# A change to a kernel

A Trainium2 kernel in raw Bass. Each change is traced through the code before it is run; then its result is given, and at the end why.

## The inputs

The reference program's inputs, by name, type and shape:

~~~text
x: float32 [16, 56, 128]
ctx_768: float32 [16, 1500, 96]
L0_xattn_w_qkv: float32 [128, 384]
L0_xattn_b_qkv: float32 [384]
L0_xattn_w_so: float32 [128, 128]
L0_xattn_b_so: float32 [128]
L0_xattn_w_q: float32 [128, 128]
L0_xattn_b_q: float32 [128]
L0_xattn_w_k: float32 [96, 128]
L0_xattn_b_k: float32 [128]
L0_xattn_w_v: float32 [96, 128]
L0_xattn_b_v: float32 [128]
L0_xattn_w_co: float32 [128, 128]
L0_xattn_b_co: float32 [128]
L0_xattn_w1: float32 [128, 512]
L0_xattn_b1: float32 [512]
L0_xattn_w2: float32 [512, 512]
L0_xattn_b2: float32 [512]
L0_xattn_w3: float32 [512, 128]
L0_xattn_b3: float32 [128]
L0_xattn_ln_g: float32 [128]
L0_xattn_ln_b: float32 [128]
L1_xattn_Wq: float32 [128, 1024]
L1_xattn_Wk: float32 [96, 1024]
L1_xattn_Wv: float32 [96, 1024]
L1_xattn_Wo: float32 [1024, 128]
L1_xattn_bo: float32 [128]
L1_xattn_gamma: float32 [128]
L1_xattn_beta: float32 [128]
~~~

## The kernel

This version passes the check below. Parts that the changes do not touch are left out, as marked.

~~~python
from contextlib import ExitStack
import numpy as np
import concourse.bass as bass
from concourse import mybir
from concourse.alu_op_type import AluOpType as ALU
ACT = mybir.ActivationFunctionType
AX = mybir.AxisListType
F32 = mybir.dt.float32
F16 = mybir.dt.float16
BF16 = mybir.dt.bfloat16
B, SQ, D = 16, 56, 128
SK, DC = 1500, 96
# ... lines 13 to 16 left out
TOK = B * SQ
TP = 2 * SQ
NT = B // 2
HALF = TOK // 2
# ... lines 21 to 26 stand in the diff
GH = H // G
PAIRS = H // 2
SCALE0 = DH0 ** -0.5
SCALE1 = DH1 ** -0.5
QT = NQ // 128
MR = 2 * QT
# ... lines 33 to 47 left out
def wait_for(eng, sem, count):
    if isinstance(count, int) and count <= 0:
        return
    eng.wait_ge(sem, count)
# ... lines 52 to 54 left out
def over_pairs(eng, body, before=(), last=1):
    for i, par in before:
        body(i, par)
    for par in (0, 1):
        body(0, par)
    with eng.Fori(1, NT - last) as i:
        body(i, 0)
        body(i, 1)
    for i in range(NT - last, NT):
        body(i, 0)
        body(i, 1)
def inside(i, par, ahead):
    return not isinstance(i, int) or 0 <= 2 * i + par + ahead < B
def program(nc, table, x, ctx_768, w_qkv, b_qkv, w_so, b_so, w_q, b_q, w_k, b_k, w_v, b_v, w_co, b_co,
            w1, b1, w2, b2, w3, b3, ln_g, ln_b, Wq, Wk, Wv, Wo, bo, gamma, beta, out):
    with ExitStack() as ctx:
        def sb_in(stack, name, shape, dt=F32):
            return stack.enter_context(nc.sbuf_tensor(name, shape, dt))
        def sb(name, shape, dt=F32):
            return sb_in(ctx, name, shape, dt)
        def sem(name):
            return ctx.enter_context(nc.semaphore(name))
        PS = ctx.enter_context(nc.psum_tensor("PS", [128, 8, 512], F32))
        tab = sb("tab", [128, C_END])
        ident = tab[:, C_ID:C_M4]
# ... lines 80 to 100 left out
        wkv16 = sb("wkv16", [DC + 1, 2, 2, D], F16)
        Qall = sb("Qall", [D, TOK], F16)
        Qrest = sb("Qrest", [D, TOK], F16)
        Q16 = sb("Q16", [96, G, TOK], F16)
        Wqk = sb("Wqk", [D, H, DC])
        cross = ExitStack()
        NPB = 4
# ... lines 108 to 115 stand in the diff
        m_part = sb_in(cross, "m_part", [128, QT, NSP])
        mtop = sb_in(cross, "mtop", [128, QT])
        mhigh = sb_in(cross, "mhigh", [128, QT], F16)
        mneg = sb_in(cross, "mneg", [128, MR])
        Os = sb_in(cross, "Os", [128, 5 * SQ])
        rs = sb_in(cross, "rs", [SQ, 4, 4])
        an = sb_in(cross, "an", [TURN, 2, 4, 2, DH0])
# ... lines 123 to 132 stand in the diff
        m_link, m_ready, m_turned, m_laid = sem("m_link"), sem("m_ready"), sem("m_turned"), sem("m_laid")
        st_done, exp_done, pv_done = sem("st_done"), sem("exp_done"), sem("pv_done")
# ... lines 135 to 141 stand in the diff
        BESIDE = [range(min(2 * c, NPC), min(2 * c + 2, NPC)) for c in range(NC + LAG0)]
        first = ctx.enter_context(ExitStack())
        wqkv = sb_in(first, "wqkv", [D, 3 * D])
        bqk = sb_in(first, "bqk", [D, 2])
        SQT = sb_in(first, "SQT", [D, B, SQ])
        SKT = sb_in(first, "SKT", [D, B, SQ])
# ... lines 148 to 162 left out
        s_top, s_sm, s_exp, s_turned, s_pt = sem("s_top"), sem("s_sm"), sem("s_exp"), sem("s_turned"), sem("s_pt")
        s_pv, s_rsum, s_ao, s_aoT, s_att = sem("s_pv"), sem("s_rsum"), sem("s_ao"), sem("s_aoT"), sem("s_att")
# ... lines 165 to 183 stand in the diff
            sp.dma_start(k_halves[slot], KH[:, slot]).then_inc(k_out, 16)
            sp.wait_ge(k_out, n * 16 + 16)
            lay(0)
            for part in (1, 2):
                wait_for(sp, st_done, ((n - 2) * NC + (part + 1) * 4) * 2)
                lay(part)
        LOOP, BESIDE_Q, OPEN = range(3)
        def work_bank(banks, k, mode):
# ... lines 192 to 238 stand in the diff
            act.wait_ge(v_made, n * 3 + k + 1)
# ... lines 240 to 256 stand in the diff
            if k == 0:
                wait_for(act, k_out, (n - 1) * 16)
            nc.scalar.activation(KH[:, par, 0, k * SP:(k + 1) * SP], PS[:, bank, 0:SP], ACT.Identity, scale=1 / WS).then_inc(k_high, 1)
        def split_keys(dve, i, par, k, mode=LOOP):
            n, bank = i * 2 + par + 2, work_bank(K_BANK, k, mode)
            dve.wait_ge(k_high, n * 3 + k + 1)
            nc.vector.scalar_tensor_tensor(out=KH[:, par, 1, k * SP:(k + 1) * SP], in0=PS[:, bank, 0:SP], scalar=1 / WS,
                                           in1=KH[:, par, 0, k * SP:(k + 1) * SP], op0=ALU.mult, op1=ALU.subtract).then_inc(k_split, 1)
        def lay_queries(pool, i, par):
            nc.gpsimd.tensor_tensor(Qmx[:, par].rearrange("p (h q) -> p h q", h=H),
                                    Qall[:].rearrange("p (b q) -> p b q", b=B)[:, bass.ds(i * 2 + par + 2, 1), :].broadcast_to([D, H, SQ]),
# ... lines 268 to 276 left out
        with nc.Block() as block:
# ... lines 278 to 290 left out
            def _(pool):
# ... lines 292 to 295 left out
                nc.gpsimd.memset(Kst[96:96 + MR].bitcast(F32), TWO_ONES).then_inc(ones_set, 1)
# ... lines 297 to 301 left out
            def _(pe):
                pe.wait_ge(table_in, 16)
                pe.wait_ge(x_in, 16)
                for t in range(NT):
                    mm = pe.transpose(PS[:, t // 4, (t % 4) * TP:(t % 4 + 1) * TP], X[:, t, :], ident[0:TP, 0:TP])
# ... lines 307 to 309 left out
                for half in range(2):
# ... lines 311 to 314 left out
                    if half == 0:
                        for k in range(NSP):
                            turn_context(pe, -1, 0, k, mode=OPEN)
            @block.vector
# ... lines 319 to 324 stand in the diff
                    dve.wait_ge(x_turned, half + 1)
                    nc.vector.tensor_copy(T128[:, half * HALF:(half + 1) * HALF], PS[:, half, 0:HALF]).then_inc(x_kept, 1)
# ... lines 327 to 330 left out
                for half in range(2):
                    for at, (s, rows_of) in enumerate(((1, SKT), (0, SQT))):
                        dve.wait_ge(qk_made, 2 * half + at + 1)
                        nc.vector.tensor_scalar(rows_of[:, half * (B // 2):(half + 1) * (B // 2)].rearrange("p b q -> p (b q)"), PS[:, 2 * s + half, 0:HALF],
                                                bqk[:, s:s + 1], None, ALU.add).then_inc(qk_kept, 1)
                    if half == 0:
                        for k in range(NSP):
                            split_context(dve, -1, 0, k, mode=OPEN)
                dve.wait_ge(wkv_high, 1)
                nc.vector.scalar_tensor_tensor(out=wkv16[:, :, 1, :], in0=wkv[:], scalar=WS, in1=wkv16[:, :, 0, :],
                                               op0=ALU.mult, op1=ALU.subtract).then_inc(wkv_split, 1)
            @block.scalar
            def _(act):
                act.wait_ge(wkv_in, 64)
                nc.scalar.activation(wkv16[:, :, 0, :], wkv[:], ACT.Identity, scale=WS).then_inc(wkv_high, 1)
# ... lines 346 to 360 left out
        with nc.Block() as block:
# ... lines 362 to 399 left out
            def _(act):
                def stage(t, slot):
                    nc.scalar.copy(Qp[:, slot, :, 0:SQ], SQT[:, bass.ds(t * 2, 2), :]).then_inc(s_staged, 1)
                    nc.scalar.copy(Xd[:, slot], spread(T128[:].rearrange("p (b q) -> p b q", b=B)[:, bass.ds(t * 2, 2), :], 2, 2)).then_inc(s_staged, 1)
                def step(t, slot):
# ... lines 405 to 412 left out
                    if there(t, -1):
                        for half in range(2):
                            act.wait_ge(s_turned, t * 2 - 1 + half)
                            nc.scalar.copy(PT[:, 4 * half:4 * half + 4].rearrange("p b c -> p (b c)"), PS[0:TP, 4 + half, :]).then_inc(s_pt, 1)
# ... lines 417 to 425 left out
            def _(pe):
                def own_values(t, slot):
# ... lines 428 to 431 left out
                    for j in range(2):
                        mm = pe.matmul(PS[0:TP, 7, j * D:(j + 1) * D], Xd[:, slot, j], wqkv[:, 2 * D:3 * D], start=True, stop=True)
# ... lines 434 to 440 stand in the diff
                    other = 1 - slot
                    if there(t, 0):
                        for j in range(2):
                            for half in range(2):
                                rows_of = slice(64 * half, 64 * half + 64)
                                mm = pe.matmul(PS[64 * j:64 * j + 64, 2 * slot + half, 0:HALF], Qp[rows_of, slot, j, :],
                                               Kbd[rows_of, slot, j], start=True, stop=True)
                            mm.then_inc(s_scores, 1)
                    if isinstance(t, int) and t == 0:
                        first_keys()
                    if isinstance(t, int) and t == 1:
                        pe.wait_ge(k_split, NSP)
                    if there(t, -2):
                        pe.wait_ge(s_ao, t - 1)
                        pe.transpose(PS[:, SB, 256:384], ao[:].rearrange("p a b c -> p (a b c)"), ident).then_inc(s_aoT, 1)
# ... lines 456 to 478 left out
            def _(dve):
                def step(t, slot):
                    if there(t, 0):
# ... lines 482 to 492 left out
                        nc.vector.tensor_tensor(Sm[:, slot].rearrange("p (a h k) -> p a h k", a=2, h=8), sc,
                                                spread(top[:, slot].rearrange("p (a h) -> p a h", a=2), 3, SQ),
                                                ALU.subtract).then_inc(s_sm, 1)
                    if isinstance(t, int) and t == 0:
                        for k in range(NSP):
                            split_keys(dve, -1, 0, k, mode=OPEN)
# ... lines 499 to 509 left out
        beyond = ExitStack()
# ... lines 511 to 516 stand in the diff
                if t % 4 == 3:
                    mm.then_inc(done, 1)
        def turn_normed(pe, tile_ready, done, base=0):
            for t in range(NT):
                pe.wait_ge(tile_ready, base + t + 1)
                mm = pe.transpose(PS[:, t // 4, (t % 4) * TP:(t % 4 + 1) * TP], normed[:, t, :], ident[0:TP, 0:TP])
# ... lines 523 to 528 left out
        def add_and_sum(dve, link, tag, made):
            for half in range(2):
                dve.wait_ge(made, half + 1)
                tiles = range(4 * half, 4 * half + 4)
                at = slice(tiles[0], tiles[-1] + 1)
                nc.vector.tensor_tensor(work[:, at], PS[0:TP, half, :].rearrange("p (t d) -> p t d", d=D), X[:, at], ALU.add).then_inc(link, 1)
# ... lines 535 to 547 left out
        def norm_tiles(dve, src, tile_ready):
            for t in range(NT):
                nc.vector.tensor_scalar(normed[:, t, :], src[:, t, :], mean_var[:, t, 0:1], spreads[:, 2, t:t + 1],
                                        ALU.subtract, ALU.mult).then_inc(tile_ready, 1)
# ... lines 552 to 554 left out
        def keep_turned_dve(dve, turned, kept, gain):
            dve.wait_ge(turned, 1)
            nc.vector.tensor_scalar(T128[:, 0:HALF], PS[:, 0, 0:HALF], gains[:, gain:gain + 1], gains[:, gain + 1:gain + 2],
                                    ALU.mult, ALU.add).then_inc(kept, 1)
        def keep_turned_act(act, turned, kept, gain):
            act.wait_ge(turned, 2)
# ... lines 561 to 571 left out
        with nc.Block() as block:
            @block.sync
            def _(sp):
                sp.wait_ge(a_high, 1)
                for block_row in range(2):
                    for g in range(G):
                        sp.dma_start(Q16[32 * block_row:32 * block_row + 32, g, :], Qall[32 * g:32 * g + 32, :]).then_inc(q_in, 16)
                sp.wait_ge(a_low, 1)
                for g in range(G):
# ... lines 581 to 586 stand in the diff
            def _(pe):
                project_tiles(pe, att, wso[:], a_proj)
# ... lines 589 to 596 left out
                for k in range(NSP):
                    turn_context(pe, -1, 1, k, mode=BESIDE_Q)
            @block.vector
            def _(dve):
# ... lines 601 to 605 left out
                nc.vector.scalar_tensor_tensor(out=Qrest[:].rearrange("p (h c) -> p h c", h=2), in0=PS[:, 6:8, 0:HALF], scalar=bq[:, 0:1],
                                               in1=Qall[:].rearrange("p (h c) -> p h c", h=2), op0=ALU.add, op1=ALU.subtract).then_inc(a_low, 1)
                for k in range(NSP):
                    split_context(dve, -1, 1, k, mode=BESIDE_Q)
            @block.scalar
            def _(act):
# ... lines 612 to 617 left out
                for k in range(NSP):
                    keep_context(act, -1, 1, k, mode=BESIDE_Q)
        with nc.Block() as block:
            @block.sync
            def _(sp):
# ... lines 623 to 628 stand in the diff
                over_pairs(sp, body, before=((-1, 1),), last=2)
                sp.wait_ge(c_out, 32 * B)
            @block.gpsimd
            def _(pool):
                def body(i, par):
                    b = i * 2 + par
                    if inside(i, par, 1):
                        slot, n = (par + 1) % 2, b + 1
                        wait_for(pool, st_done, b * NC * 2)
                        if isinstance(i, int) and i < 0:
                            pool.wait_ge(q_in, 16 * 3 * G)
                        wait_for(pool, m_laid, b + 1)
                        for g in range(G):
                            q = nc.gpsimd.tensor_tensor(
                                Qst[0:96, slot, g].rearrange("p (j q) -> p j q", j=GH),
                                Q16[:, g, :].rearrange("p (b q) -> p b q", b=B)[:, bass.ds(n, 1), :].broadcast_to([96, GH, SQ]),
                                spread(tab[0:96, C_M4:C_MM], 2, SQ), ALU.mult)
                        q.then_inc(q_laid, 1)
# ... lines 647 to 652 stand in the diff
            def _(pe):
                def scores_t(i, par, c):
                    n = i * 2 + par
                    if c == 0:
                        for part in range(NSP):
                            pe.wait_ge(kst_in[part], n * 48 + 48)
                        pe.wait_ge(q_laid, n + 1)
                        pe.wait_ge(m_laid, n + 1)
                    for half in range(2):
                        u = 2 * c + half
                        wait_for(pe, exp_done, n * 2 * NC + u - 2)
                        for g in (2 * half, 2 * half + 1):
                            mm = pe.matmul(PS[0:KC, u % 3, (g % 2) * 224:(g % 2 + 1) * 224],
                                           Kst[:, par, g, c * KC:(c + 1) * KC], Qst[:, par, g, :], start=True, stop=True)
                        mm.then_inc(st_done, 1)
                def values(i, par, c):
                    n = i * 2 + par
                    pe.wait_ge(exp_done, (n * NC + c) * 2 + 2)
                    if c == 0:
                        pe.wait_ge(v_kept, n * 3 + 3)
# ... lines 673 to 678 left out
                def score_piece(i, par, k):
                    slot, n = (par + 1) % 2, i * 2 + par + 1
                    t, part = PIECES[k]
                    if k == 0:
                        pe.wait_ge(qmx_laid, n + 1)
                    if t == 0:
                        pe.wait_ge(k_high, n * 3 + part + 1)
                    wait_for(pe, s_reduced, n * NPC + k - 1)
                    pe.matmul(PS[:, 6 + k % 2, 0:SP], Qmx[:, slot, t * 128:(t + 1) * 128],
                              KH[:, slot, 0, part * SP:(part + 1) * SP], start=True, stop=True).then_inc(s_filled, 1)
# ... lines 689 to 695 left out
                def turn_attention(n):
                    pe.wait_ge(an_ready, n + 1)
                    pe.transpose(PS[:, WB, 0:TURN], an[:].rearrange("p a b c d -> p (a b c d)"), ident[0:TURN, 0:TURN]).then_inc(an_turned, 1)
                def turn_maximum(i, par):
                    n = i * 2 + par + 1
                    pe.wait_ge(m_ready, n + 1)
                    pe.matmul(PS[96:96 + MR, MB, 0:128], mneg[:], ident, start=True, stop=True).then_inc(m_turned, 1)
                def body(i, par):
                    b = i * 2 + par
                    has_b, has_1, has_2, has_old = inside(i, par, 0), inside(i, par, 1), inside(i, par, 2), inside(i, par, -1)
                    at_start = not has_b
                    for c in range(NC + LAG0):
# ... lines 708 to 711 left out
                            score_piece(i, par, k)
# ... lines 713 to 720 stand in the diff
                            turn_output(b - 1, b * 3 + 8 if has_2 else None)
                        if has_1 and not at_start and c in V_AT:
# ... lines 723 to 729 left out
                over_pairs(pe, body, before=((-1, 1),))
                turn_output(B - 1, None)
                turn_attention(B - 1)
            @block.scalar
            def _(act):
                def keep_output(n):
                    act.wait_ge(pv_done, n * NC + NC)
                    nc.scalar.copy(Os[:, 0:4 * SQ], PS[:, OB, 0:4 * SQ]).then_inc(o_kept, 1)
                def keep_attention(n):
                    act.wait_ge(an_turned, n + 1)
                    nc.scalar.copy(att[:].rearrange("p (b q) -> p b q", b=B)[:, bass.ds(n, 1), :],
                                   PS[:, WB, 0:SQ].unsqueeze(1)).then_inc(att_kept, 1)
                def body(i, par):
                    b = i * 2 + par
                    has_b, has_1, has_2, has_old = inside(i, par, 0), inside(i, par, 1), inside(i, par, 2), inside(i, par, -1)
                    at_start = not has_b
                    if has_b and has_old:
                        keep_output(b - 1)
                    for c in range(NC + LAG0):
                        for half in range(2) if has_b and c < NC else ():
                            u = 2 * c + half
                            act.wait_ge(st_done, b * 2 * NC + u + 1)
                            if half == 0:
# ... lines 753 to 760 stand in the diff
                            keep_attention(b - 1)
                        if has_1 and not at_start and c in V_AT:
                            keep_values(act, i, par, V_AT[c])
                over_pairs(act, body, before=((-1, 1),))
                keep_output(B - 1)
                keep_attention(B - 1)
            @block.vector
            def _(dve):
                def reduce_piece(i, par, k):
# ... lines 770 to 773 left out
                    t, part = PIECES[k]
                    nc.vector.tensor_reduce(m_part[:, t, part:part + 1], PS[:, 6 + k % 2, 0:SP], AX.X, ALU.max).then_inc(s_reduced, 1)
                def normalise(n):
                    dve.wait_ge(o_turned, n + 1)
                    w = PS[0:SQ, WB, :].rearrange("p (k t c) -> p k t c", k=4, t=4)
# ... lines 779 to 785 left out
                def body(i, par):
                    b = i * 2 + par
                    has_b, has_1, has_2, has_old = inside(i, par, 0), inside(i, par, 1), inside(i, par, 2), inside(i, par, -1)
                    at_start = not has_b
                    for c in range(NC):
# ... lines 791 to 798 stand in the diff
                            normalise(b - 1)
                        for k in pieces[1:]:
                            reduce_piece(i, par, k)
                    if has_1:
# ... lines 803 to 810 left out
                        nc.vector.tensor_tensor(mneg[:, QT:], mhigh[:], mtop[:], ALU.subtract).then_inc(m_ready, 1)
                        dve.wait_ge(m_turned, n + 1)
                        nc.vector.tensor_tensor(Qst[96:96 + MR, slot].rearrange("p g c -> p (g c)").rearrange("p (t q) -> p t q", t=QT),
                                                spread(PS[96:96 + MR, MB, 0:128], 1, QT),
                                                spread(tab[96:96 + MR, C_MM:C_M16], 2, 128), ALU.mult).then_inc(m_laid, 1)
                over_pairs(dve, body, before=((-1, 1),))
                normalise(B - 1)
        beyond.close()
        cross.close()
        late = ExitStack()
# ... lines 821 to 828 stand in the diff
        n_ones, n_cx = sem("n_ones"), [sem("n_cx0"), sem("n_cx1")]
        n_in = [[sem("n_high0"), sem("n_high1")], [sem("n_low0"), sem("n_low1")]]
        n_st, n_fill, n_red, n_mlink = sem("n_st"), sem("n_fill"), sem("n_red"), sem("n_mlink")
        O1, W1, S1 = 4, 6, (3, 7)
        PIECES1 = [(t, part) for part in range(NSP) for t in range(QT)]
        def load_halves(sp, i, par, half, queries_made=None, ahead=False):
            slot, n = (par + 1) % 2, i * 2 + par + 1
            keys, queries = ((cTh, Qh), (cTl, Ql))[half]
# ... lines 837 to 843 stand in the diff
        def score_piece1(pe, i, par, k):
            slot, n = (par + 1) % 2, i * 2 + par + 1
            t, part = PIECES1[k]
# ... lines 847 to 853 stand in the diff
            dve.wait_ge(n_fill, (b + 1) * 21 + k + 1)
            if k == 0:
                wait_for(dve, n_mlink, (b + 1) * 3)
            t, part = PIECES1[k]
            nc.vector.tensor_reduce(m21[:, t, part:part + 1], PS[:, S1[k % 2], 0:SP], AX.X, ALU.max).then_inc(n_red, 1)
        Wvo16 = sb_in(late, "Wvo16", [DC, 2, H, D], F16)
# ... lines 860 to 884 left out
        with nc.Block() as block:
# ... lines 886 to 897 left out
            def _(pool):
                nc.gpsimd.memset(cTh[96:96 + MR].bitcast(F32), TWO_ONES).then_inc(n_ones, 1)
# ... lines 900 to 906 left out
                nc.gpsimd.tensor_tensor(Wvo16[:, 1], Wvo, Wvo16[:, 0], ALU.subtract).then_inc(wvo_split, 1)
            @block.tensor
            def _(pe):
# ... lines 910 to 945 left out
                for h in range(H):
                    at = 64 * (h % 2)
# ... lines 948 to 952 left out
                for h in range(H):
                    at = 64 * (h % 2)
# ... lines 955 to 970 left out
            def _(act):
                for made, kept, out_, bank, rows_in in ((wqT_made, wqT_kept, WqT, 2, D), (wkT_made, wkT_kept, WkT, 4, DC), (wvT_made, wvT_kept, WvT, 6, DC)):
                    act.wait_ge(made, 1)
                    nc.scalar.copy(out_[:].rearrange("p (a b) c -> p a (b c)", a=2), PS[:, bank:bank + 2, 0:4 * rows_in]).then_inc(kept, 1)
# ... lines 975 to 1001 left out
            def _(dve):
# ... lines 1003 to 1009 left out
                for t in range(NT):
                    nc.vector.scalar_tensor_tensor(out=work[:, t, :], in0=work[:, t, :], scalar=mean_var[:, t, 0:1], in1=rows[:, R_G, :],
                                                   op0=ALU.subtract, op1=ALU.mult).then_inc(d_link, 1)
# ... lines 1013 to 1021 left out
                for n in range(2 * H):
                    dve.wait_ge(g_high, n + 1)
                    half, h = divmod(n, H)
                    at = slice(8 * half, 8 * half + 8)
                    nc.vector.tensor_tensor(QK[:, 1, at, h, :], PS[0:DC, QK_BANKS[n % 6], 0:HALF].rearrange("p (b q) -> p b q", b=8),
                                            QK[:, 0, at, h, :], ALU.subtract).then_inc(g_low, 1)
# ... lines 1028 to 1030 left out
        NP = 4
# ... lines 1032 to 1061 left out
        with nc.Block() as block:
            @block.sync
            def _(sp):
                def load_context(i, par):
                    slot, n = par, i * 2 + par + 2
                    wait_for(sp, n_st, (n - 2) * 2 * NC + 2 * (LAG + 2))
                    sp.dma_start(d_cx[:, slot], ctx_768[n].rearrange("(p c) d -> p c d", c=NC)).then_inc(n_cx[slot], 16)
                def body(i, par):
# ... lines 1070 to 1083 left out
            def _(pool):
                def body(i, par):
                    b = i * 2 + par
                    for c in range(NC):
                        if inside(i, par, 0) and not low_on_dve[c]:
                            pool.wait_ge(n_exp, (b * NC + c) * 2 + 2)
                            high = P1[:, c % NP].bitcast(BF16)[:, 1::2]
                            nc.gpsimd.tensor_tensor(Pl[:, c % NP], P1[:, c % NP], high, ALU.subtract).then_inc(n_low_p, 1)
                        if inside(i, par, 1) and c == 4:
                            slot, n = (par + 1) % 2, b + 1
                            pool.wait_ge(n_cn, n + 1)
                            nc.gpsimd.tensor_tensor(cNl[:, slot], d_cx[:, slot], cNh[:, slot, :, 0:DC], ALU.subtract).then_inc(n_cnl, 1)
                over_pairs(pool, body, before=((-1, 1),))
            @block.tensor
            def _(pe):
                def scores_t(i, par, c, half):
                    n, u = i * 2 + par, 2 * c + half
                    if u == 0:
                        pe.wait_ge(n_in[1][par], i * 32 + 32)
                        pe.wait_ge(n_mlaid, n + 1)
# ... lines 1104 to 1112 stand in the diff
                        if low_on_dve[c]:
                            pe.wait_ge(n_low_d, n * DV + sum(low_on_dve[:c + 1]))
# ... lines 1115 to 1119 left out
                    for t in tiles:
                        o = PS[:, O1 + t // 4, (t % 4) * ON:(t % 4) * ON + DC + 1]
                        cols = slice(t * 128, (t + 1) * 128)
                        high = P1[:, c % NP].bitcast(BF16)[:, 1::2][:, cols]
                        pe.matmul(o, high, cNh[:, par, c, :], start=(c == 0 and t % 4 == 0), stop=False, skip_group_check=True)
                        pe.matmul(o[:, 0:DC], high, cNl[:, par, c, :], start=False, stop=False, skip_group_check=True)
                        mm = pe.matmul(o, Pl[:, c % NP, cols], cNh[:, par, c, :], start=False, stop=(c == NC - 1), skip_group_check=True)
# ... lines 1127 to 1142 left out
                def turn_maximum(i, par):
# ... lines 1144 to 1149 left out
                    pe.matmul(PS[96:96 + MR, W1, 0:128], mn1[:], ident, start=True, stop=True).then_inc(n_mturned, 1)
                def body(i, par):
# ... lines 1152 to 1174 left out
                pe.wait_ge(n_ot, B * 2 - 2)
# ... lines 1176 to 1179 left out
            def _(act):
                def body(i, par):
# ... lines 1182 to 1184 left out
                    for c in range(NC):
                        for half in range(2) if has_b else ():
                            u = 2 * c + half
                            act.wait_ge(n_st, b * 2 * NC + u + 1)
                            if half == 0:
                                wait_for(act, n_pv, b * NC + c - NP + 1)
                            nc.scalar.activation(P1[:, c % NP, half * HALF:(half + 1) * HALF], PS[0:KC, u % 3, 0:HALF], ACT.Exp).then_inc(n_exp, 1)
                        if has_1 and c == 3:
                            act.wait_ge(n_cx[slot], (i + (par + 1) // 2) * 16 + 16)
                            wait_for(act, n_pv, b * NC)
                            nc.scalar.copy(cNh[:, slot, :, 0:DC], d_cx[:, slot]).then_inc(n_cn, 1)
# ... lines 1196 to 1210 left out
            def _(dve):
# ... lines 1212 to 1235 left out
                def body(i, par):
# ... lines 1237 to 1241 left out
                    def negate_maximum():
# ... lines 1243 to 1252 left out
                        nc.vector.tensor_tensor(mn1[:, QT:], mh1[:], mt1[:], ALU.subtract).then_inc(n_mready, 1)
                    def lay_maximum():
                        n = b + 1
                        dve.wait_ge(n_mturned, n + 1)
                        nc.vector.tensor_tensor(Qh[96:96 + MR, slot].rearrange("p (t q) -> p t q", t=QT),
                                                spread(PS[96:96 + MR, W1, 0:128], 1, QT),
                                                spread(tab[96:96 + MR, C_MM:C_M16], 2, 128), ALU.mult).then_inc(n_mlaid, 1)
                    for c in range(NC + LAG):
# ... lines 1261 to 1265 left out
                        if has_b and 0 < c <= NC and low_on_dve[c - 1]:
                            dve.wait_ge(n_exp, (b * NC + c) * 2)
                            high = P1[:, (c - 1) % NP].bitcast(BF16)[:, 1::2]
                            nc.vector.tensor_tensor(Pl[:, (c - 1) % NP], P1[:, (c - 1) % NP], high, ALU.subtract).then_inc(n_low_d, 1)
# ... lines 1270 to 1302 left out
~~~

## The check

Each version is built for the chip and then run in the instruction-level simulator with its race detector on. The run must end, and the outputs must be finite and agree with the reference within bounds. A version can fail by a data race, a semaphore race, a deadlock, NaN or inf, wrong values, a read of memory that it has not written, or a refusal by the build. The simulator fills memory that was never written with NaN and refuses most reads of bytes that still belong to an earlier tile.

## Change 1, to the kernel above

~~~diff
--- before.py
+++ after.py
@@ -21,6 +21,7 @@
 NQ = H * SQ
 KC = 125
 NC = SK // KC
+KP = 128
 SP = 500
 NSP = SK // SP
 G = 4
@@ -108,8 +109,8 @@
         LAG0 = 2
         TURN = 72
         cx = sb_in(cross, "cx", [KC, 2, NC, DC])
-        cHi = sb_in(cross, "cHi", [DC + 1, 2, SK], F16)
-        cLo = sb_in(cross, "cLo", [DC, 2, SK], F16)
+        cHi = sb_in(cross, "cHi", [128, 2, NC, KP], F16)
+        cLo = sb_in(cross, "cLo", [128, 2, NC, KP], F16)
         KH = sb_in(cross, "KH", [D, 2, 2, SK], F16)
         Kst = sb_in(cross, "Kst", [96 + MR, 2, G, SK], F16)
         Vst = sb_in(cross, "Vst", [KC, 2, NC, PAIRS, 32])
@@ -123,10 +124,11 @@
         x_steps = sem("x_steps")
         cx_in = [sem("cx_in0"), sem("cx_in1")]
         k_out, kst_in = sem("k_out"), [sem(f"kst_in{part}") for part in range(NSP)]
-        c_halves = nc.dram_tensor("c_halves", (B, 2, DC, SK), F16, kind="Internal").ap()
+        c_halves = nc.dram_tensor("c_halves", (B, 2, DC, NC * KP), F16, kind="Internal").ap()
         k_halves = nc.dram_tensor("k_halves", (2, D, 2, SK), F16, kind="Internal").ap()
         ct_ones, v_zero, ones_set, zeros_set = sem("ct_ones"), sem("v_zero"), sem("ones_set"), sem("zeros_set")
         ct_turned, ct_kept, ct_split, c_out = sem("ct_turned"), sem("ct_kept"), sem("ct_split"), sem("c_out")
+        cx_high, cx_low, cx_blank, ct_in = sem("cx_high"), sem("cx_low"), sem("cx_blank"), sem("ct_in")
         k_made, k_high, k_split = sem("k_made"), sem("k_high"), sem("k_split")
         v_made, v_kept, q_laid, qmx_laid = sem("v_made"), sem("v_kept"), sem("q_laid"), sem("qmx_laid")
         s_filled, s_reduced = sem("s_filled"), sem("s_reduced")
@@ -135,7 +137,7 @@
         o_kept, o_turned, r_ready, an_ready, an_turned, att_kept = (
             sem("o_kept"), sem("o_turned"), sem("r_ready"), sem("an_ready"), sem("an_turned"), sem("att_kept"))
         OB, WB, WB2, MB = 4, 5, 3, 7
-        T_BANK, K_BANK, V_BANK = (WB, WB2, WB), (WB2, WB, WB2), WB2
+        K_BANK, V_BANK = (WB2, WB, WB2), WB2
         V_AT = {7: 0, 9: 1, 12: 2}
         PIECES = [(t, part) for part in range(NSP) for t in range(QT)]
         NPC = len(PIECES)
@@ -165,19 +167,49 @@
         SB = 6
         def load_context(sp, i, par, ahead):
             slot, pair, n = (par + ahead) % 2, i + (par + ahead) // 2, i * 2 + par + ahead
-            wait_for(sp, ct_turned, (n - 1) * 3)
+            if isinstance(n, int) and n < 4:
+                wait_for(sp, ct_turned, (n - 1) * 3)
+            if not isinstance(n, int) or n > 2:
+                sp.wait_ge(cx_low, n - 2)
             sp.dma_start(cx[:, slot], ctx_768[n].rearrange("(p c) d -> p c d", c=NC)).then_inc(cx_in[slot], 16)
         def store_context(sp, i, par, ahead):
             slot, n = (par + ahead) % 2, i * 2 + par + ahead
-            sp.wait_ge(ct_split, n * 3 + 3)
+            context_there(sp, n)
             at = bass.ds(n, 1)
-            sp.dma_start(c_halves[at, 0].rearrange("b p k -> p b k"), cHi[0:DC, slot:slot + 1, :]).then_inc(c_out, 16)
-            sp.dma_start(c_halves[at, 1].rearrange("b p k -> p b k"), cLo[:, slot:slot + 1, :]).then_inc(c_out, 16)
+            for half, rows_of in enumerate((cHi, cLo)):
+                if half == 1:
+                    wait_for(sp, c_out, n * 32)
+                sp.dma_start(c_halves[at, half].rearrange("b p k -> p b k"),
+                             rows_of[0:DC, slot:slot + 1].rearrange("p s c k -> p s (c k)")).then_inc(c_out, 16)
+        def turned_by_dma(n):
+            return not isinstance(n, int) or n >= 2
+        def context_there(eng, n):
+            if turned_by_dma(n):
+                eng.wait_ge(ct_in, (n - 1) * 32)
+            else:
+                eng.wait_ge(ct_split, n * 3 + 3)
+        def round_rows(act, i, par, ahead):
+            slot, pair, n = (par + ahead) % 2, i + (par + ahead) // 2, i * 2 + par + ahead
+            act.wait_ge(cx_in[slot], pair * 16 + 16)
+            wait_for(act, ct_in, (n - 2) * 32)
+            nc.scalar.copy(cxh[0:KC, :, 0:DC], cx[:, slot]).then_inc(cx_high, 1)
+        def split_rows(pool, i, par, ahead):
+            slot, n = (par + ahead) % 2, i * 2 + par + ahead
+            pool.wait_ge(cx_high, n - 1)
+            nc.gpsimd.tensor_tensor(cxl[0:KC, :, 0:DC], cx[:, slot], cxh[0:KC, :, 0:DC], ALU.subtract).then_inc(cx_low, 1)
+        def turn_rows(sp, i, par, ahead):
+            slot, n = (par + ahead) % 2, i * 2 + par + ahead
+            if isinstance(n, int):
+                sp.wait_ge(cx_low, n - 1)
+            for natural, turned in ((cxh, cHi), (cxl, cLo)):
+                sp.dma_start_transpose(turned[:, slot], natural[:].rearrange("p c d -> p (c d)")).then_inc(ct_in, 16)
         def lay_keys(sp, i, par, ahead):
             slot, n = (par + ahead) % 2, i * 2 + par + ahead
             def lay(part):
                 cols = slice(part * SP, (part + 1) * SP)
                 for block_row, half in enumerate((0, 1, 0)):
+                    if part == 2 and block_row == 1:
+                        wait_for(sp, v_made, n * 3)
                     sp.dma_start(Kst[32 * block_row:32 * block_row + 32, slot, :, cols],
                                  k_halves[slot, :, half, cols].rearrange("(g r) k -> r g k", g=G)).then_inc(kst_in[part], 16)
             sp.wait_ge(k_split, n * 3 + 3)
@@ -192,47 +224,43 @@
             if mode == OPEN:
                 return 4 + k
             return (4, 5, 2)[k] if mode == BESIDE_Q else banks[k]
-        def turn_context(pe, i, par, k, mode=LOOP):
+        def turn_context(pe, i, par, k, mode):
             slot, pair, n = par, i + 1, i * 2 + par + 2
             if k == 0:
                 pe.wait_ge(cx_in[slot], pair * 16 + 16)
-                wait_for(pe, att_kept, n - 3)
-            elif mode != LOOP:
-                pass
-            elif k == 1:
-                pe.wait_ge(v_kept, (n - 1) * 3)
-            else:
-                pe.wait_ge(ct_split, n * 3 + 1)
             for c in range(4):
-                mm = pe.transpose(PS[0:DC, work_bank(T_BANK, k, mode), c * KC:(c + 1) * KC], cx[:, slot, 4 * k + c, :], ident[0:KC, 0:KC])
+                mm = pe.transpose(PS[0:DC, work_bank(None, k, mode), c * KC:(c + 1) * KC], cx[:, slot, 4 * k + c, :], ident[0:KC, 0:KC])
             mm.then_inc(ct_turned, 1)
         def k_piece(pe, i, par, k, mode=LOOP):
             n = i * 2 + par + 2
             if mode == OPEN:
                 pe.wait_ge(ct_split, n * 3 + k + 1)
-            elif k < 2:
-                pe.wait_ge(ct_split, n * 3 + 2 + k)
+            elif k == 0:
+                context_there(pe, n)
+                pe.wait_ge(v_kept, (n - 1) * 3)
+            elif k == 1:
+                wait_for(pe, att_kept, n - 3)
             else:
                 pe.wait_ge(k_split, n * 3 + 1)
-            o = PS[:, work_bank(K_BANK, k, mode), 0:SP]
-            at = slice(k * SP, (k + 1) * SP)
-            pe.matmul(o, wkv16[:, 0, 0, :], cHi[:, par, at], start=True, stop=False)
-            pe.matmul(o, wkv16[:, 0, 1, :], cHi[:, par, at], start=False, stop=False)
-            pe.matmul(o, wkv16[0:DC, 0, 0, :], cLo[:, par, at], start=False, stop=True).then_inc(k_made, 1)
+            o = PS[:, work_bank(K_BANK, k, mode), 0:SP].rearrange("p (c k) -> p c k", c=4)
+            high, low = cHi[0:DC + 1, par, 4 * k:4 * k + 4, 0:KC], cLo[0:DC, par, 4 * k:4 * k + 4, 0:KC]
+            pe.matmul(o, wkv16[:, 0, 0, :], high, start=True, stop=False)
+            pe.matmul(o, wkv16[:, 0, 1, :], high, start=False, stop=False)
+            pe.matmul(o, wkv16[0:DC, 0, 0, :], low, start=False, stop=True).then_inc(k_made, 1)
         def v_piece(pe, i, par, k, early=False):
             n, slot = i * 2 + par + 1, (par + 1) % 2
             if k == 0:
-                pe.wait_ge(ct_split, n * 3 + 3)
+                context_there(pe, n)
                 if inside(i, par, 2) and not early:
                     pe.wait_ge(k_split, n * 3 + 6)
             else:
                 pe.wait_ge(v_kept, n * 3 + k)
             for c in range(4):
-                at = slice((4 * k + c) * KC, (4 * k + c + 1) * KC)
+                high, low = cHi[0:DC + 1, slot, 4 * k + c, 0:KC], cLo[0:DC, slot, 4 * k + c, 0:KC]
                 o = PS[0:KC, V_BANK, c * D:(c + 1) * D]
-                pe.matmul(o, cHi[:, slot, at], wkv16[:, 1, 0, :], start=True, stop=False)
-                pe.matmul(o, cHi[:, slot, at], wkv16[:, 1, 1, :], start=False, stop=False)
-                mm = pe.matmul(o, cLo[:, slot, at], wkv16[0:DC, 1, 0, :], start=False, stop=True)
+                pe.matmul(o, high, wkv16[:, 1, 0, :], start=True, stop=False)
+                pe.matmul(o, high, wkv16[:, 1, 1, :], start=False, stop=False)
+                mm = pe.matmul(o, low, wkv16[0:DC, 1, 0, :], start=False, stop=True)
             mm.then_inc(v_made, 1)
         def keep_values(act, i, par, k):
             n, slot = i * 2 + par + 1, (par + 1) % 2
@@ -240,17 +268,17 @@
             wait_for(act, pv_done, (n - 1) * NC)
             nc.scalar.activation(Vst[:, slot, 4 * k:4 * k + 4, :, 0:16],
                                  PS[0:KC, V_BANK, :].rearrange("p (c a d) -> p c a d", c=4, a=PAIRS), ACT.Identity, scale=1 / WS).then_inc(v_kept, 1)
-        def keep_context(act, i, par, k, mode=LOOP):
-            n, bank = i * 2 + par + 2, work_bank(T_BANK, k, mode)
+        def keep_context(act, i, par, k, mode):
+            n, bank = i * 2 + par + 2, work_bank(None, k, mode)
             act.wait_ge(ct_turned, n * 3 + k + 1)
             if k == 0:
                 wait_for(act, c_out, (n - 1) * 32)
-            nc.scalar.copy(cHi[0:DC, par, k * SP:(k + 1) * SP], PS[0:DC, bank, 0:SP]).then_inc(ct_kept, 1)
-        def split_context(dve, i, par, k, mode=LOOP):
-            n, bank = i * 2 + par + 2, work_bank(T_BANK, k, mode)
+            nc.scalar.copy(cHi[0:DC, par, 4 * k:4 * k + 4, 0:KC], PS[0:DC, bank, 0:SP].rearrange("p (c k) -> p c k", c=4)).then_inc(ct_kept, 1)
+        def split_context(dve, i, par, k, mode):
+            n, bank = i * 2 + par + 2, work_bank(None, k, mode)
             dve.wait_ge(ct_kept, n * 3 + k + 1)
-            nc.vector.tensor_tensor(cLo[:, par, k * SP:(k + 1) * SP], PS[0:DC, bank, 0:SP],
-                                    cHi[0:DC, par, k * SP:(k + 1) * SP], ALU.subtract).then_inc(ct_split, 1)
+            nc.vector.tensor_tensor(cLo[0:DC, par, 4 * k:4 * k + 4, 0:KC], PS[0:DC, bank, 0:SP].rearrange("p (c k) -> p c k", c=4),
+                                    cHi[0:DC, par, 4 * k:4 * k + 4, 0:KC], ALU.subtract).then_inc(ct_split, 1)
         def keep_keys(act, i, par, k, mode=LOOP):
             n, bank = i * 2 + par + 2, work_bank(K_BANK, k, mode)
             act.wait_ge(k_made, n * 3 + k + 1)
@@ -319,6 +347,8 @@
             def _(dve):
                 nc.vector.memset(Qp[:], 0.0).then_inc(qp_zero, 1)
                 nc.vector.memset(cHi[DC:DC + 1].bitcast(F32), TWO_ONES).then_inc(ct_ones, 1)
+                nc.vector.memset(cHi[0:DC, :, :, KC:KP], 0.0).then_inc(ct_ones, 1)
+                nc.vector.memset(cLo[0:DC, :, :, KC:KP], 0.0).then_inc(ct_ones, 1)
                 nc.vector.memset(Os[:, 4 * SQ:], 0.0).then_inc(zeros_set, 1)
                 nc.vector.memset(an[:], 0.0).then_inc(zeros_set, 1)
                 for half in range(2):
@@ -434,7 +464,7 @@
                     mm.then_inc(s_v, 1)
                 def first_keys():
                     pe.wait_ge(wkv_split, 1)
-                    pe.wait_ge(ct_ones, 1)
+                    pe.wait_ge(ct_ones, 3)
                     for k in range(NSP):
                         k_piece(pe, -1, 0, k, mode=OPEN)
                 def step(t, slot):
@@ -511,6 +541,8 @@
         Qst = sb_in(beyond, "Qst", [96 + MR, 2, G, GH * SQ], F16)
         Qmx = sb_in(beyond, "Qmx", [D, 2, NQ], F16)
         Pb = sb_in(beyond, "Pb", [KC, NPB, NQ])
+        cxh = sb_in(beyond, "cxh", [128, NC, KP], F16)
+        cxl = sb_in(beyond, "cxl", [128, NC, KP], F16)
         def project_tiles(pe, src, w, done):
             for t in range(NT):
                 mm = pe.matmul(PS[0:TP, t // 4, (t % 4) * D:(t % 4 + 1) * D], src[:, t * TP:(t + 1) * TP], w, start=True, stop=True)
@@ -581,6 +613,11 @@
                     sp.dma_start(Q16[64:96, g, :], Qrest[32 * g:32 * g + 32, :]).then_inc(q_in, 16)
             @block.gpsimd
             def _(pool):
+                nc.gpsimd.memset(cxh[:], 0.0).then_inc(cx_blank, 1)
+                nc.gpsimd.memset(cxl[:], 0.0).then_inc(cx_blank, 1)
+                pool.wait_ge(cx_blank, 1)
+                nc.gpsimd.memset(cxh[:, :, DC:DC + 1], 1.0).then_inc(cx_blank, 1)
+                pool.wait_ge(cx_blank, 3)
                 pool.wait_ge(a_high, 1)
                 lay_queries(pool, -1, 0)
             @block.tensor
@@ -623,6 +660,8 @@
                 def body(i, par):
                     if inside(i, par, 3):
                         load_context(sp, i, par, 3)
+                    if inside(i, par, 2) and not (isinstance(i, int) and i < 0):
+                        turn_rows(sp, i, par, 2)
                     if inside(i, par, 2):
                         store_context(sp, i, par, 2)
                         lay_keys(sp, i, par, 2)
@@ -647,6 +686,8 @@
                     if inside(i, par, 2):
                         wait_for(pool, s_filled, (b + 1) * NPC)
                         lay_queries(pool, i, par)
+                    if inside(i, par, 3):
+                        split_rows(pool, i, par, 3)
                 over_pairs(pool, body, before=((-1, 1),))
                 norm_to_residual(pool, x_steps, R_CO)
             @block.tensor
@@ -713,8 +754,6 @@
                         if has_b and c % 2 == 1 and c >= LAG0 + 1:
                             values(i, par, c - LAG0 - 1)
                             values(i, par, c - LAG0)
-                        if has_2 and not at_start and c < 3:
-                            turn_context(pe, i, par, c)
                         if has_2 and 3 <= c < 6:
                             k_piece(pe, i, par, c - 3)
                         if has_b and has_old and c == 6:
@@ -753,8 +792,8 @@
                                 wait_for(act, pv_done, b * NC + c - NPB + 1)
                             nc.scalar.activation(Pb[:, c % NPB, half * HALF:(half + 1) * HALF], PS[0:KC, u % 3, 0:HALF],
                                                  ACT.Exp, scale=SCALE0).then_inc(exp_done, 1)
-                        if has_2 and not at_start and c < 3:
-                            keep_context(act, i, par, c)
+                        if c == 6 and inside(i, par, 3):
+                            round_rows(act, i, par, 3)
                         if has_2 and 3 <= c < 6:
                             keep_keys(act, i, par, c - 3)
                         if has_b and has_old and c == 8:
@@ -791,8 +830,6 @@
                         pieces = list(BESIDE[c]) if has_1 else []
                         for k in pieces[:1]:
                             reduce_piece(i, par, k)
-                        if has_2 and not at_start and 1 <= c < 4:
-                            split_context(dve, i, par, c - 1)
                         if has_2 and 4 <= c < 7:
                             split_keys(dve, i, par, c - 4)
                         if has_b and has_old and c == 7:
@@ -821,8 +858,8 @@
         QK = late.enter_context(nc.sbuf_tensor("QK", [DC, 2, B, H, SQ], F16))
         d_cx = sb_in(late, "d_cx", [KC, 2, NC, DC])
         cNh = sb_in(late, "cNh", [KC, 2, NC, DC + 1], F16)
-        cTh = sb_in(late, "cTh", [DC + MR, 2, SK], F16)
-        cTl = sb_in(late, "cTl", [DC, 2, SK], F16)
+        cTh = sb_in(late, "cTh", [DC + MR, 2, NC, KP], F16)
+        cTl = sb_in(late, "cTl", [DC, 2, NC, KP], F16)
         Qh = sb_in(late, "Qh", [DC + MR, 2, NQ], F16)
         Ql = sb_in(late, "Ql", [DC, 2, NQ], F16)
         m21 = sb_in(late, "m21", [128, QT, NSP])
@@ -837,7 +874,7 @@
             if half == 0 and not ahead:
                 wait_for(sp, n_st, (n - 1) * 2 * NC)
             at = bass.ds(n, 1)
-            sp.dma_start(keys[0:DC, slot:slot + 1, :], c_halves[at, half].rearrange("b p k -> p b k")).then_inc(n_in[half][slot], 16)
+            sp.dma_start(keys[0:DC, slot:slot + 1].rearrange("p s c k -> p s (c k)"), c_halves[at, half].rearrange("b p k -> p b k")).then_inc(n_in[half][slot], 16)
             if queries_made is not None:
                 sp.wait_ge(queries_made, H)
             sp.dma_start(queries[0:DC, slot].rearrange("p (h q) -> p h q", h=H).unsqueeze(1), QK[:, half, at]).then_inc(n_in[half][slot], 16)
@@ -847,7 +884,7 @@
             if k == 0:
                 pe.wait_ge(n_in[0][slot], (i + (par + 1) // 2) * 32 + 32)
             wait_for(pe, n_red, n * 21 + max(k - 1, 0))
-            pe.matmul(PS[:, S1[k % 2], 0:SP], Qh[0:DC, slot, t * 128:(t + 1) * 128], cTh[0:DC, slot, part * SP:(part + 1) * SP],
+            pe.matmul(PS[:, S1[k % 2], 0:SP], Qh[0:DC, slot, t * 128:(t + 1) * 128], cTh[0:DC, slot, 4 * part:4 * part + 4, 0:KC],
                       start=True, stop=True).then_inc(n_fill, 1)
         def reduce_piece1(dve, i, par, k):
             b = i * 2 + par
@@ -1104,9 +1141,9 @@
                     wait_for(pe, n_exp, n * 2 * NC + u - 2)
                     at, cols = slice(c * KC, (c + 1) * KC), slice(half * HALF, (half + 1) * HALF)
                     o = PS[0:KC, u % 3, 0:HALF]
-                    pe.matmul(o, cTh[:, par, at], Qh[:, par, cols], start=True, stop=False)
-                    pe.matmul(o, cTh[0:DC, par, at], Ql[:, par, cols], start=False, stop=False)
-                    pe.matmul(o, cTl[:, par, at], Qh[0:DC, par, cols], start=False, stop=True).then_inc(n_st, 1)
+                    pe.matmul(o, cTh[:, par, c, 0:KC], Qh[:, par, cols], start=True, stop=False)
+                    pe.matmul(o, cTh[0:DC, par, c, 0:KC], Ql[:, par, cols], start=False, stop=False)
+                    pe.matmul(o, cTl[:, par, c, 0:KC], Qh[0:DC, par, cols], start=False, stop=True).then_inc(n_st, 1)
                 def values(i, par, c, tiles):
                     n = i * 2 + par
                     if tiles[0] == 0:
~~~

### Trace

1. Hunks in order.
- `KP = 128`; `cHi`, `cLo` become [128, 2, 12, 128] F16; `c_halves` rows become 1536 wide; new semaphores `cx_high`, `cx_low`, `cx_blank`, `ct_in`; `T_BANK` removed.
- `load_context` changes its waits; `store_context` waits through `context_there` and on `c_out`; new `round_rows` (ACT), `split_rows` (Pool), `turn_rows` (SP, DMA transpose); `lay` gains a `v_made` wait.
- `turn_context` loses its LOOP waits; `k_piece` and `v_piece` change waits and take padded views; `keep_context`, `split_context` write padded views.
- Two DVE memsets of pad columns; `ct_ones` wait 3; `cxh`, `cxl` [128, 12, 128] F16 in `beyond`, blanked on Pool.
- Loop bodies call the new helpers and drop the three context helpers; `cTh`, `cTl` and their readers padded.

2. Schedule, with b = 2i+par, from −1 to 15. PE still turns n = 0 and 1, so `ct_turned`, `ct_kept`, `ct_split` end at 6. At body b: SP loads n = b+3, then turns, stores and lays n = b+2; ACT rounds and Pool splits n = b+3. After split n: `cx_high` = `cx_low` = n−1. After turn n: `ct_in` = (n−1)·32. The call at line 629 passes par 1 at b = −1, so it stores n = 1 on `ct_split` ≥ 6.

3. `cx` slot reuse. Load n=2 waits `ct_turned` ≥ 3, so turn 0 has read slot 0. Load 3 waits `ct_turned` ≥ 6 and `cx_low` ≥ 1. Load n ≥ 4 waits `cx_low` ≥ n−2, which is split n−1 done; split n−2 came earlier and followed round n−2. From n = 3 on, load n−1 has landed before load n is issued, since split n−1 sits behind `cx_in`. Closed. SP's loop covers i = 1..5, n = 5..14, so the symbolic branch is valid there.

4. Does `turn_rows` wait for its sources inside `Fori`, where `isinstance(n, int)` is false? `load_context` in the same body waited `cx_low` ≥ (b+3)−2 = b+1, and turn n = b+2 needs n−1 = b+1. Equal. At b = 13 there is no load, and i = 6 is an int, so `sp.wait_ge(cx_low, 14)` is issued. Closed by the load's wait.

5. `cxh`, `cxl` have one buffer. Round n waits `ct_in` ≥ (n−2)·32: both transposes of n−1 are done. n=3: 32; n=15: 416. Split n waits `cx_high` ≥ n−1, so it inherits this, and round n follows split n−1 through turn n−1. The blanking finishes at `cx_blank` ≥ 3 in the previous block: rows 125..127 and columns 97..127 are zero, column 96 of `cxh` is 1.0, so transposed row 96 of `cHi` is the ones row. Nothing unwritten is transposed.

6. Overwrite of `cHi[:, slot]`, `cLo[:, slot]` by turn n against the readers of n−2. The removed `keep_context` carried `c_out` ≥ (n−1)·32.
- Stores of n−2: store n−1 waits `c_out` ≥ (n−1)·32 before its second DMA, on SP, before turn n.
- `k_piece` n−2: `lay_keys` n−2 waited `k_split` ≥ (n−2)·3+3.
- `v_piece` n−2: `lay(2)` of n−1 waits `v_made` ≥ 3(n−1), the count after values n−2. For n=2, SP at b = −1 waits `v_made` ≥ 3, values 0. For n=15: 42.
All three data orders hold in time. Does the `v_made` wait deadlock? SP at body b needs values n = b+1, which PE makes in body b at c = 7, 9, 12 from `ct_in` ≥ b·32, issued a body earlier. No cycle. The early values of n=0 sit in lines left out.

7. Is the `c_out` wait count unambiguous? `if half == 1: wait_for(sp, c_out, n * 32)`. For n=1: DMAs 0-high, 0-low, 1-high are issued with no `c_out` wait before 1-high. The store of n=0 returns from `wait_for` at count 0, so nothing printed holds 1-high behind 0-low. Unless the lines left out hold 1-high behind 0-low, the wait ≥ 32 can be met by 0-high, 1-high and no 0-low, or by partial counts of all three. The Trainium skill, "DMA: Bandwidth & Descriptors", states that two DMAs in flight on one semaphore let the later one's early completions fill the count, and that completion is not FIFO per issuing engine. A block boundary may lie between stores 0 and 1; those lines are left out.

8. The same question for n=2, all printed. SP at b=−1 issues 1-high, waits ≥ 32, issues 1-low, then `lay_keys` 1. At b=0: load 3, turn 2, `ct_in` ≥ 32, issue 2-high, wait `c_out` ≥ 64. Is anything between proving that 1-low landed? The waits are `k_split`, `k_out`, `v_made`, `ct_turned`, `cx_low`, `ct_in`. None is on `c_out`, and ACT's `c_out` wait in `keep_context` no longer runs in the loop. `k_out`, `ct_in` completions are later DMAs on the same queue; the same skill page says a strongly ordered semaphore write lands after every earlier write of that SDMA engine. A 96-partition store uses 16 engines, the 128-partition `k_halves` store also 16, so `k_out` ≥ 32 after 1-low implies 1-high and 1-low have written, with their increments ahead in ring order. On the chip the count 64 is therefore reached before 2-high is issued. As semaphore edges, though, 2-high's increment of `c_out` is unordered with a wait for 64 while 1-low's increment is not known complete: the value 64 can be formed from 0h, 0l, 1h, 2h.

9. Is that placement deliberate? The `v_made` wait stands before the second DMA of `lay(2)` and the `c_out` wait before the second store; both ride on a DMA with a free wait. The passing code has `kst_in[part]` per part, waited at full multiples `n*48+48`, and formerly ACT's `c_out` ≥ (n−1)·32 at `keep_context` n came before store n through `ct_split`. At the new wait an increment past the awaited value is issued before the wait. The passing `cx_in0/1`, `n_in` per slot avoid exactly this overlap.

10. `ct_in`: two transposes per n, waits only at multiples of 32. Turn n+1 is issued after `cx_low` ≥ n, behind round n+1's wait `ct_in` ≥ (n−1)·32, and after SP's own wait in store n. Unambiguous. `ct_ones` is waited at its full 3.

11. PSUM. Removed with `turn_context`: `att_kept` ≥ n−3 (bank 5), `v_kept` ≥ (n−1)·3 (bank 3), `ct_split`. `k_piece` 0 (bank 3) takes `v_kept`, piece 1 (bank 5) takes `att_kept`, piece 2 (bank 3) keeps `k_split` ≥ 3n+1. Same counts, matching banks. The wait `b*3+8` in `turn_output` names a semaphore in lines left out; it equals `k_split` 3n+2 for n = b+2, bank 5's reader.

12. Legality. DMA transpose on SP, F16, SBUF destination, 128 partitions, one stream: within the constraints listed. Destination is [128,12,128] against a [128,1536] source; the builder's reading of it is not printed. Pool has only SBUF operands. The moving view [97,4,125] with step 128 gives 500 columns, one bank. Pad columns for n = 0, 1 are memset on rows 0..95 before the full-width store; row 96 is memset whole. Growth: `cxh`, `cxl` 3072 bytes each, plus 144 bytes each for four tensors; the total cannot be formed.

13. Weighing. Data orders, counts, banks and initialisation close. The open item is step 8: 2-high is issued on `c_out` before the wait for 64, on every trip from n=2, with the prior low store confirmed only through queue order. That is a wait different increments can meet, so a semaphore race report is the likeliest failure; a data race of turn n on `cLo` follows from the same gap, later. A pass requires the detector to credit queue order, as through `k_out` or `ct_in`. Forecast: semaphore race on `c_out`.

Verdict before the run: it fails with a semaphore race (chance of passing: 40 in 100).

### Result

The version deadlocked.

~~~text
DeadlockException: Deadlock detected!
simulate(): machine quiescent with 11 timeline(s) still parked — deadlock:
  The program has branches, so an instruction said to be still to come may never run.
  Core 0: ACT is stuck at I-4016 (RegisterAlu, just before kernel.py:195): cx_in0 (Sem101) is 128 and must be >= 144. Everything found on this core that adds to it has run; SP I-1186 (DMACopy, kernel.py:174) is the last in program order.
  Core 0: DVE is stuck at I-4646 (TensorReduce, kernel.py:814): s_filled (Sem126) is 310 and must be >= 311. PE I-2111 (Matmult, kernel.py:728) adds 1 on each pass of its loop, and PE is stuck in that loop at I-2875; 62 more instructions would add to it.
  Core 0: SP is stuck at I-1280 (DMACopy, kernel.py:213): st_done (Sem132) is 329 and must be >= 336. PE I-2092 (Matmult, kernel.py:706) adds 1 on each pass of its loop, and PE is stuck in that loop at I-2875; 95 more instructions would add to it.
  Core 0: PL is stuck at I-1414 (TensorTensor, kernel.py:199): cx_high (Sem115) is 14 and must be >= 15. ACT I-3823 (TensorCopy, kernel.py:195) adds 1 on each pass of its loop, and ACT is stuck in that loop at I-4016; 
~~~

## Trying a fix

The message holds ACT in `round_rows` on `cx_in0`, 128 against 144, and Pool in `split_rows` on `cx_high`, 14 against 15. Eight slot-0 loads, n=0 to 14, give 128; 144 is pair 8, so n=16, one past B-1. `inside` always answers true for a symbolic `i`. `over_pairs` with default `last=1` loops i to 6, so body b=13 rounds and splits n=16, while SP with `last=2` loads nothing. ACT halts there; PE, DVE and SP wait downstream. The new `inside(i, par, 3)` calls on ACT and Pool set it off. Both loops must end at i=5, so that i=6 is an integer and guarded. An extra load would read past `ctx_768`. PE and DVE look ahead at most two in printed lines and may keep `last=1`.

~~~diff
--- before.py
+++ after.py
@@ -689,5 +689,5 @@
                     if inside(i, par, 3):
                         split_rows(pool, i, par, 3)
-                over_pairs(pool, body, before=((-1, 1),))
+                over_pairs(pool, body, before=((-1, 1),), last=2)
                 norm_to_residual(pool, x_steps, R_CO)
             @block.tensor
@@ -801,5 +801,5 @@
                         if has_1 and not at_start and c in V_AT:
                             keep_values(act, i, par, V_AT[c])
-                over_pairs(act, body, before=((-1, 1),))
+                over_pairs(act, body, before=((-1, 1),), last=2)
                 keep_output(B - 1)
                 keep_attention(B - 1)
~~~

With `last=2`, body b=12 still rounds and splits n=15, and b=13 skips both, so `cx_high` and `cx_low` end at 14, the highest count awaited. Integer bodies for i=6 follow the form already used at i=7. No space or semaphore is added. The remaining risk is a second fault in the last bodies or the padded later phase, or a late report on `c_out`; the first run came to b=13 without one. Chance of passing: 85 in 100.

The patched version passed the check.

The pass confirms that ACT made one call of `round_rows` too many and Pool one call of `split_rows` too many, both for n = 16, and that `last=2` cures it without adding a wait. The patch gives up nothing of the change; i = 6 becomes a peeled body on both engines. A default of `last=2` in `over_pairs` would be another place, but it was not tried and would also change the other loops that use the default. The two edits were tested only together. The `c_out` wait stayed as it was and drew no report; the patched version was not run on a chip.

## Why change 1 failed

The rule comes from the code: `inside` guards nothing inside `Fori(1, NT - last)`, so the peeled tail has to cover the largest look-ahead in the body. Before the change ACT and Pool looked at most 2 ahead, and the last symbolic body reached 13 + 2 = 15 < B. A look-ahead of 3 in both bodies of a trip needs `last` to be at least 2. A chip would hang too, since no instruction supplies the missing increment.

The trace in hindsight. Step 2 wrote "ACT rounds and Pool splits n = b+3" and never bounded n; step 5 ended at "n=15: 416", as if `inside(i, par, 3)` stopped those calls. Step 3 made the needed check for one engine only: "SP's loop covers i = 1..5". The printed ACT and Pool calls to `over_pairs` lacked SP's `last=2`. No step ran their last symbolic trip, so step 13's "counts ... close" is false.

Step 13 ranked the `c_out` wait as the likeliest failure. The patched version keeps that wait and passes. An increment that a wait did not count is also safe when it is ordered after those that it counted. Step 8 had found such an order for n = 2 through `k_out`, then set it aside and called 2-high's increment unordered. The pass does not by itself prove that order on a chip.

To carry over. When a change adds a call with a larger look-ahead to a body whose range guard is always true for a symbolic loop index, run the last symbolic trip on every engine that received the call. Compare each engine's peeled tail (`last`) with that of the engine producing the awaited increments.
